# A change to a kernel

A Trainium2 kernel in raw Bass. Each change is traced through the code before it is run; then its result is given, and at the end why.

## The inputs

The reference program's inputs, by name, type and shape:

~~~text
L0_attn_query: float32 [1, 4096, 256]
L0_attn_Wq: float32 [256, 256]
L0_attn_bq: float32 [256]
L0_attn_Wk: float32 [256, 256]
L0_attn_bk: float32 [256]
L0_attn_Wv: float32 [256, 256]
L0_attn_bv: float32 [256]
L0_attn_Wo: float32 [256, 256]
L0_attn_bo: float32 [256]
L0_attn_gq: float32 [256]
L0_attn_betaq: float32 [256]
L0_attn_gk: float32 [256]
L0_attn_betak: float32 [256]
L0_attn_gv: float32 [256]
L0_attn_betav: float32 [256]
L0_attn_go: float32 [256]
L0_attn_betao: float32 [256]
L0_attn_scale: float32 []
L0_ffn_scale: float32 [256]
L0_ffn_centroids: float32 [8, 256]
L0_ffn_up_w: float32 [8, 256, 1024]
L0_ffn_down_w: float32 [8, 512, 256]
~~~

## The kernel

This version passes the check below. Parts that the changes do not touch are left out, as marked.

~~~python
from contextlib import ExitStack
import concourse.bass as bass
from concourse import mybir
ALU = mybir.AluOpType
ACT = mybir.ActivationFunctionType
AX = mybir.AxisListType
F32 = mybir.dt.float32
F32R = mybir.dt.float32r
BF16 = mybir.dt.bfloat16
I32 = mybir.dt.int32
U16 = mybir.dt.uint16
P = 128
N = 4096
D = 256
DC = D // P
NT = N // P
E = 8
HID = 512
HC = HID // P
ST = NT + E - 1
RING = 6
CH = 4
CT = CH * P
NCH = NT // CH
YW = 3 * D + E
ROWA = 2 * D + 2
RA = 12
LN_EPS = 1e-5
RMS_EPS = 1e-6
# ... lines 30 to 36 stand in the diff
    with ExitStack() as ctx:
        sem = lambda name: ctx.enter_context(nc.semaphore(name))
        block_arena = [(nc.sbuf_base + 63) // 64 * 64]
        def place(name, shape, dt, at=None):
            size = 4 if dt in (F32, F32R, I32) else 2
            for n in shape[1:]:
                size *= n
            size = (size + 31) // 32 * 32
            if at is None:
                at = block_arena[0]
                block_arena[0] += size
            return nc.alloc_sbuf_tensor_at(name, shape, dt, offset=at), at
        up_raw, at_up = place("up_raw", [P, E, DC, 2 * HID], F32)
        up_lo, _ = place("up_lo", [P, E, DC, 2 * HID], F32R, at=at_up)
        down_sb, at_down = place("down_sb", [P, E, HC, D], F32)
        v_sp, _ = place("v_sp", [P, NT, D], BF16, at=at_down)
        q_t, _ = place("q_t", [P, NCH, DC, CT], BF16, at=at_down + 2 * NT * D)
        w_raw, _ = place("w_raw", [P, 4, DC, D + 1], F32, at=at_down)
        w_ctr, _ = place("w_ctr", [P, 4, DC, D], F32, at=at_down + 8448)
        ctr, _ = place("ctr", [P, DC, D], F32, at=at_down + 16896)
        up_hi, at_hi = place("up_hi", [P, E, DC, 2 * HID], F32R)
        xs, _ = place("xs", [P, NT, D], F32, at=at_hi)
        q_sp, _ = place("q_sp", [P, RING, D], BF16, at=at_hi + 32768)
        k_sp, _ = place("k_sp", [P, RING, D], BF16, at=at_hi + 32768 + 2 * RING * D)
# ... lines 61 to 68 left out
        wo_hi, _ = place("wo_hi", [P, DC, D], F32R)
        wo_lo, _ = place("wo_lo", [P, DC, D], F32R)
        thr, at_thr = place("thr", [P, 4 * D], F32)
        b_row, at_brow = place("b_row", [P, 4 * D], BF16)
        b_pick, _ = place("b_pick", [P, P], BF16)
# ... lines 74 to 79 left out
        fs_row, _ = place("fs_row", [P, D], F32)
        cst, _ = place("cst", [P, C_END], BF16)
        ident16, _ = place("ident16", [P, P], BF16)
        ones16, _ = place("ones16", [P, P], BF16)
        at_w_end = block_arena[0]
        xn, at_xn = zip(*[place(f"xn{k}", [P, D + 2], F32) for k in range(4)])
        ident, _ = place("ident", [P, P], F32)
        mean_w, _ = place("mean_w", [P, P], F32, at=at_small + 4096)
        ones32, _ = place("ones32", [P, P], F32)
        zeros16, _ = place("zeros16", [P, CT], BF16, at=at_set)
        vec_raw, _ = place("vec_raw", [NV, P], F32, at=at_set + 1024)
        vc, _ = place("vc", [P, NV], F32)
        cen_raw, _ = place("cen_raw", [E, D], F32, at=at_set + 2048)
        cen_fs, _ = place("cen_fs", [E, D + 1], F32, at=at_set + 3072)
        fs_e, _ = place("fs_e", [E, D], F32, at=at_set + 4160)
        cen_t, _ = place("cen_t", [P, DC, E], F32, at=at_set + 5184)
        beta8, _ = place("beta8", [8, P], F32, at=at_set + 5248)
        sgn8, _ = place("sgn8", [8, P], BF16, at=at_set + 5760)
        lim8, _ = place("lim8", [8, 4, P], F32, at=at_set + 6016)
# ... lines 99 to 105 stand in the diff
        inv_var, _ = place("inv_var", [P, NT], F32)
        var_in, _ = place("var_in", [P, NT, 2], F32)
        inv_std, _ = place("inv_std", [P, NT, 2], F32)
        pv, _ = place("pv", [P, 2, 4], F32)
        nmr, _ = place("nmr", [P, NT], F32)
        ss, _ = place("ss", [P, NT, 4], F32)
        rs, _ = place("rs", [P, NT, 4], F32)
        ny, _ = place("ny", [P, E], F32)
        dots, _ = place("dots", [P, NT, E + 1], F32, at=at_small + 6912)
        ra, _ = place("ra", [P, NT, E], F32, at=at_xh[0])
        rb, _ = place("rb", [P, NT, E], F32, at=at_xh[1])
        hot, _ = place("hot", [P, NT, E], F32, at=at_xl[0])
        hot16, _ = place("hot16", [P, NT, E], BF16, at=at_small + 4608)
        eidx, _ = place("eidx", [P, E], F32)
        lev, _ = place("lev", [P, NT], F32)
        rt, _ = place("rt", [P, 4, NT], F32)
        r8, _ = place("r8", [P, 6, E], F32)
        col_no, _ = place("col_no", [P, P], F32)
        tile_base, _ = place("tile_base", [P, NT], F32)
        row_no, _ = place("row_no", [P, 1], F32)
        tile_no, _ = place("tile_no", [P, ST], F32)
        tcmp, _ = place("tcmp", [1, ST, E], F32, at=at_small + 5632)
        tex, _ = place("tex", [1, ST], F32)
        expert, _ = place("expert", [1, ST], I32)
        slot_id, _ = place("slot_id", [P, ST], I32)
        pool_passed, dve_passed = sem("pool_passed"), sem("dve_passed")
        sc16, _ = place("sc16", [P, D], BF16)
        sv_row, _ = place("sv_row", [P, D], F32, at=at_sq[0])
        m_f, _ = place("m_f", [P, D], F32, at=at_xl[1])
        m_hi, _ = place("m_hi", [P, D], BF16, at=at_sq[1])
        m_lo, _ = place("m_lo", [P, D], BF16, at=at_sq[1] + 2 * D)
        neg16, _ = place("neg16", [P, 2], BF16)
        thr2, _ = place("thr2", [P, 2], F32)
# ... lines 139 to 146 left out
        high_hot, _ = place("high_hot", [P, HT, ST], BF16, at=at_brow)
        assert 2 * HT * ST <= 6 * D and 4 * HT * ST <= 12 * D
        assert at_high[1] + 4 * HT * ST <= block_arena[0]
        slot_f, _ = place("slot_f", [P, ST], F32)
        over = [at_w]
        def over_weights(name, n, shape, dt=F32):
            made = []
# ... lines 154 to 165 left out
        bank = [ctx.enter_context(nc.psum_tensor(f"bank{k}", [P, 512], F32)) for k in range(8)]
        rows_a = nc.dram_tensor("rows_a", (N, ROWA), F32, kind="Internal").ap()
        lim_rows = nc.dram_tensor("lim_rows", (8, P), F32, kind="Internal").ap()
# ... lines 169 to 175 left out
        sum_rows = cst[:, C_SUM:C_END]
        ld_w = [sem(f"ld_w{p}") for p in range(4)]
        ld_c, ld_t, ld_b, x_loaded = sem("ld_c"), sem("ld_t"), sem("ld_b"), sem("x_loaded")
        x_copied, up_loaded, down_loaded = sem("x_copied"), sem("up_loaded"), sem("down_loaded")
        consts_set = sem("consts_set")
        vec_turned, w_turned, vec_kept, bias_mean = sem("vec_turned"), sem("w_turned"), sem("vec_kept"), sem("bias_mean")
        cols_made, sgn_rows, w_based, ctr_made, w_high = (sem("cols_made"), sem("sgn_rows"), sem("w_based"),
                                                         sem("ctr_made"), sem("w_high"))
        thr_kept, b_kept, cen_summed, w_split = sem("thr_kept"), sem("b_kept"), sem("cen_summed"), sem("w_split")
        ld_f, cen_scaled, cen_turned, cen_kept = sem("ld_f"), sem("cen_scaled"), sem("cen_turned"), sem("cen_kept")
        ld_eye, ld_vec, ld_beta, x_first = sem("ld_eye"), sem("ld_vec"), sem("ld_beta"), sem("x_first")
# ... lines 187 to 194 stand in the diff
        group_n, aggr_done, norm_n, sq_done = sem("group_n"), sem("aggr_done"), sem("norm_n"), sem("sq_done")
        out_n, neg_made, rows_clear = sem("out_n"), sem("neg_made"), sem("rows_clear")
        stats_done, rstd_done, xn_done, rms_put = sem("stats_done"), sem("rstd_done"), sem("xn_done"), sem("rms_put")
        xt_done, hi_done, lo_done = sem("xt_done"), sem("hi_done"), sem("lo_done")
        row_put = [sem(f"row_put{k}") for k in range(4)]
        qk_done, v_done, squared, rs_done = sem("qk_done"), sem("v_done"), sem("squared"), sem("rs_done")
        spiked, dots_done, var_n, st_n = sem("spiked"), sem("dots_done"), sem("var_n"), sem("st_n")
        ms_n = sem("ms_n")
        inv_n, nx_done, table_read = sem("inv_n"), sem("nx_done"), sem("table_read")
        sums_done, qt_done, qt_kept = sem("sums_done"), sem("qt_done"), sem("qt_kept")
        hot_done, ranks_done, pos_done, slot_hot, slots_summed, slots_made = (
            sem("hot_done"), sem("ranks_done"), sem("pos_done"), sem("slot_hot"), sem("slots_summed"), sem("slots_made"))
        m_done, cvec_done, sv_done = sem("m_done"), sem("cvec_done"), sem("sv_done")
        at_done, at_spiked, wo_done, wo_sq, wo_rs, s_made = (sem("at_done"), sem("at_spiked"), sem("wo_done"),
                                                            sem("wo_sq"), sem("wo_rs"), sem("s_made"))
        s_put = [sem(f"s_put{k}") for k in range(2)]
        got_a, got_s = ([sem(f"{name}{k}") for k in range(4)] for name in ("got_a", "got_s"))
        sent = [sem(f"sent{k}") for k in range(4)]
        ext_done, ext_kept, up_done, gate_done, act_done = (sem("ext_done"), sem("ext_kept"), sem("up_done"),
                                                          sem("gate_done"), sem("act_done"))
        up_high, up_ready, ext_high = sem("up_high"), sem("up_ready"), sem("ext_high")
        hid_high, d_high, d_low = sem("hid_high"), sem("d_high"), sem("d_low")
        eht_done, eht_kept, down_done, z_done, g_done, sg_done, o_done = (
            sem("eht_done"), sem("eht_kept"), sem("down_done"), sem("z_done"), sem("g_done"), sem("sg_done"), sem("o_done"))
        def after(eng, s, count):
            if not isinstance(count, int) or count > 0:
                eng.wait_ge(s, count)
        def tile_of(buffer, t):
            return buffer[:, bass.ds(t, 1), :].rearrange("p a n -> p (a n)")
        def chain(eng, s):
            count = [0]
            def step(ins):
                count[0] += 1
                ins.then_inc(s, 1)
                eng.wait_ge(s, count[0])
            return step
        block = ctx.enter_context(nc.Block())
        @block.sync
        def _(sp):
# ... lines 234 to 243 left out
            sp.dma_start(cst[:, :].bitcast(U16), consts).then_inc(ld_t, 16)
            def load_group(g):
                sp.wait_ge(x_loaded, 16 * g)
# ... lines 247 to 268 left out
                if c:
                    sp.wait_ge(s_made, CH * c)
                    sp.dma_start(rows_s[(c - 1) * CT:c * CT, :].rearrange("(t p) n -> p t n", p=P),
                                 s_out[(c - 1) % 2][:, :, :]).then_inc(s_put[(c - 1) % 2], 16)
# ... lines 273 to 280 stand in the diff
            pe.wait_ge(eye_kept, 1)
            pe.wait_ge(sgn_made, 1)
            for n in range(8):
                last = pe.matmul(bank[6 + n // 4][:, n % 4 * P:(n % 4 + 1) * P], ident16[0:8, n:n + 1].broadcast_to([8, P]),
# ... lines 285 to 307 left out
            def sums():
                pe.wait_ge(vec_kept, 1)
                pe.wait_ge(consts_set, 4)
                pe.matmul(bank[6][:, 8:16], mean_w[:, :], vc[:, B_:B_ + 8], start=True, stop=True)
                pe.wait_ge(sq_cen, 1)
                for c in range(DC):
                    last = pe.matmul(bank[6][:, 0:E], ones32[:, :], small[:, 64 + E * c:64 + E * c + E],
# ... lines 315 to 326 stand in the diff
                t, s = k + RA * i, k % 2
                pe.wait_ge(xn_done, t + 1)
                if k == 0:
                    pe.wait_ge(vec_kept, 1)
                    pe.wait_ge(cols_set, 2)
                after(pe, lo_done, t)
# ... lines 333 to 335 left out
            def project(k, i):
# ... lines 337 to 340 left out
                for to, c0, c1, done in ((qk_bank[k % 3], 0, 2 * D, qk_done), (v_bank[s], 2 * D, YW, v_done)):
                    if done is qk_done:
                        if k >= 3:
                            pe.wait_ge(spiked, 3 * (t - 2))
                    else:
                        if k == 0:
# ... lines 347 to 349 left out
                            pe.wait_ge(fs_kept, 1)
                        after(pe, dots_done, t - 1)
                    for n, (left, right) in enumerate(((x_hi, w_hi), (x_hi, w_lo), (x_lo, w_hi))):
                        for c in range(DC):
                            last = pe.matmul(to[:, 0:c1 - c0], left[s][:, c, :], right[:, c, c0:c1],
                                             start=(n == 0 and c == 0), stop=(n == 2 and c == DC - 1))
                    last.then_inc(done, 1)
# ... lines 357 to 363 stand in the diff
                pe.wait_ge(spiked, 3 * (t + 1))
                after(pe, qt_kept, t)
                for c in range(DC):
                    last = pe.transpose(qt_bank[:, 64 * c:64 * c + 64].bitcast(BF16),
# ... lines 368 to 373 left out
                pe.matmul(bank[6][:, D:2 * D], pick[:, bass.ds(4 * t, P)], tile_of(v_sp, t),
                          start=False, stop=False, skip_group_check=True).then_inc(sums_done, 1)
            def step_a(k, i):
                if k < NT:
                    transpose_x(k, i)
                if 0 <= k - 1 < NT:
# ... lines 380 to 385 stand in the diff
                                 ident[0:NV, FS_ + c:FS_ + c + 1].broadcast_to([NV, P]), vec_raw[:, :], start=True, stop=True)
            last.then_inc(fs_rows, 1)
            turn_centroids()
            centre(1, bank[2])
            step_a(0, 0)
            pe.wait_ge(cen_kept, 1)
            centre(2, bank[3])
            step_a(1, 0)
# ... lines 394 to 400 stand in the diff
                    step_a(k, i)
            def attend_near(c, h):
                ps, hs = bank[h], slice(h * P, (h + 1) * P)
                if c == 0:
                    pe.wait_ge(lo_done, NT)
                    after(pe, spiked, 3 * (NT - 1) * h)
# ... lines 407 to 416 left out
            def attend_sums(c, h):
                ps, hs = bank[h], slice(h * P, (h + 1) * P)
                pe.matmul(ps[:, :], sc16[:, hs], blk_tab[:, c * CT:(c + 1) * CT], start=False, stop=False)
                for part in (m_hi, m_lo):
                    last = pe.matmul(ps[:, :], part[:, hs], q_t[:, c, h, :], start=False,
                                     stop=(part is m_lo))
                last.then_inc(at_done, 1)
            def attend(c):
                for h in range(DC):
                    attend_near(c, h)
                    attend_sums(c, h)
# ... lines 428 to 438 stand in the diff
                    after(pe, s_made, CH * (c - 2) + 2 * pair + 2)
                    for n in range(2):
                        tl = 2 * pair + n
# ... lines 442 to 450 left out
            pe.matmul(bank[7][:, 0:D], sum_rows, sc16[:, :], start=True, stop=True).then_inc(sv_done, 1)
            pe.wait_ge(m_done, 2)
            pe.wait_ge(neg_made, 1)
# ... lines 454 to 551 left out
        def _(act):
            act.dma_start(vec_raw[:, :], vectors).then_inc(ld_vec, 16)
            act.dma_start(ident[:, :], eye).then_inc(ld_eye, 16)
            act.dma_start(beta8[:, :], vectors[BETA_:BETA_ + 8, :]).then_inc(ld_beta, 16)
            act.dma_start(cen_raw[:, :], centroids).then_inc(ld_c, 16)
            act.dma_start(fs_e[:, :], vectors[FS_:FS_ + DC, :].rearrange("a b -> (a b)").unsqueeze(0)
                          .broadcast_to([E, D])).then_inc(ld_f, 16)
            act.wait_ge(consts_set, 2)
# ... lines 560 to 566 stand in the diff
                    act.wait_ge(x_loaded, 16 * (k // 4 + RA // 4 * i + 1))
                if k >= 4:
                    act.wait_ge(xt_done, t - 3)
                    act.wait_ge(sq_done, t - 3)
                    act.wait_ge(row_put[k % 4], 16 * (k // 4 + RA // 4 * i))
                act.activation(xn[k % 4][:, 0:D], tile_of(xs, t), ACT.Identity, bias=nmr[:, bass.ds(t, 1)],
                               scale=inv_std[:, bass.ds(t, 1), 0:1].rearrange("p a b -> p (a b)")).then_inc(xn_done, 1)
            def base(p):
# ... lines 575 to 588 left out
            act.activation(fs_row[:, :], bank[5][:, 0:D], ACT.Copy).then_inc(fs_kept, 1)
            normalize(0, 0)
            act.wait_ge(cen_kept, 1)
            act.activation(w_hi[:, :, 3 * D:YW], cen_t[:, :, :], ACT.Copy).then_inc(w_high, 1)
# ... lines 593 to 599 stand in the diff
                    act.wait_ge(xt_done, t + 1)
                    act.activation(x_hi[s][:, :, :], xt_bank[:, 0:D].rearrange("p (c n) -> p c n", c=DC),
                                   ACT.Copy).then_inc(hi_done, 1)
                if k + 1 < NT:
                    normalize(k + 1, i)
                if k >= 1:
                    u, su = t - 1, (k - 1) % 2
                    act.wait_ge(qk_done, u + 1)
                    if k == 1:
                        act.wait_ge(table_read, 1)
                    for n in range(3):
                        if n == 2:
                            act.wait_ge(v_done, u + 1)
                        after(act, squared, 3 * (u - 1) + n + 1)
                        src = qk_bank[(k - 1) % 3][:, n * D:(n + 1) * D] if n < 2 else v_bank[su][:, 0:D]
                        act.activation(junk[n][:, :], src, ACT.Square,
                                       accum_out=tile_of(ss, u)[:, n:n + 1]).then_inc(squared, 1)
                    act.wait_ge(sq_done, u + 1)
                    after(act, nx_done, u)
                    act.activation(junk[3][:, :], sq[su][:, :], ACT.Square,
                                   accum_out=tile_of(dots, u)[:, E:E + 1]).then_inc(nx_done, 1)
            step_a(0, 0)
# ... lines 622 to 634 stand in the diff
                for pair in range(2):
                    act.wait_ge(wo_done, 2 * c + pair + 1)
                    for n in range(2):
                        m = 2 * pair + n
                        after(act, wo_sq, CH * (c - 1) + m + 1)
                        act.activation(junk[m][:, :], bank[2 + 2 * s + pair][:, n * D:(n + 1) * D], ACT.Square,
                                       accum_out=ss_out(c, m)).then_inc(wo_sq, 1)
            def ss_out(c, n):
                return ss[:, bass.ds(c * CH + n, 1), 3:4].rearrange("p a b -> p (a b)")
            def high_parts(e):
                for half in range(DC):
                    if e == E - 1:
# ... lines 647 to 656 stand in the diff
                if c == 3:
                    act.wait_ge(pos_done, 2)
                if c < NCH - 3:
                    high_parts(c + 2)
            def turned_high(k, i):
# ... lines 662 to 664 left out
                act.activation(e_xh[k % 2][:, :, :], bank[7][:, 0:D].rearrange("p (c n) -> p c n", c=DC),
                               ACT.Copy).then_inc(ext_high, 1)
# ... lines 667 to 669 left out
            def step_c(k, i):
# ... lines 671 to 675 left out
                if 0 <= k - 1 < ST:
# ... lines 677 to 679 left out
                    act.activation(d_hi[:, :, :], down_sb[:, bass.ds(e, 1), :, :].rearrange("p a c n -> p (a c) n"),
                                   ACT.Copy).then_inc(d_high, 1)
# ... lines 682 to 702 left out
        def _(dve):
            V = nc.vector
            step = chain(dve, dve_n)
            V.memset(zeros16[:, :], 0.0).then_inc(consts_set, 1)
            step(V.memset(ctr[:, :, :], 1.0 / D))
            for m, val in ((ones16, 1.0), (ones32, 1.0), (mean_w, 1.0 / D)):
                V.memset(m[:, :], val).then_inc(consts_set, 1)
            dve.wait_ge(ld_eye, 16)
            V.tensor_copy(ident16[:, :], ident[:, :]).then_inc(eye_kept, 1)
            dve.wait_ge(ld_vec, 16)
            gain8 = vec_raw[G_:G_ + 8, :]
            V.tensor_scalar(sgn8[:, :], gain8, 0.0, 2.0, ALU.is_ge, ALU.mult).then_inc(sgn_made, 1)
            for c in range(DC):
                last = V.tensor_tensor(ctr[:, c, c * P:(c + 1) * P], ctr[:, c, c * P:(c + 1) * P], ident[:, :], ALU.subtract)
            step(last)
            dve.wait_ge(vec_turned, 1)
            V.tensor_copy(vc[:, :], bank[4][:, 0:NV]).then_inc(vec_kept, 1)
            dve.wait_ge(vec_kept, 1)
# ... lines 721 to 754 stand in the diff
                V.tensor_tensor(x_lo[s][:, :, :], xt_bank[:, 0:D].rearrange("p (c n) -> p c n", c=DC),
                                x_hi[s][:, :, :].bitcast(F32), ALU.subtract).then_inc(lo_done, 1)
            def centred(p):
                dve.wait_ge(sgn_rows, p // 2 + 1)
                V.scalar_tensor_tensor(w_ctr[:, p, :, :],
                                       bank[6 + p // 2][:, p % 2 * D:(p % 2 + 1) * D].unsqueeze(1).broadcast_to([P, DC, D]),
                                       -1.0, ctr[:, :, :], ALU.add, ALU.mult).then_inc(ctr_made, 1)
            def weights_low(p, source):
                dve.wait_ge(w_high, p + 1 if p < 1 else p + 2)
                hi, lo = (w[:, :, p * D:(p + 1) * D] if p < 3 else o[:, :, :] for w, o in ((w_hi, wo_hi), (w_lo, wo_lo)))
                V.scalar_tensor_tensor(lo, source[:, :].rearrange("p (c n) -> p c n", c=DC), 1.0 if p < 3 else -1.0,
                                       hi.bitcast(F32), ALU.mult, ALU.subtract).then_inc(w_split, 1)
            centred(0)
# ... lines 768 to 781 stand in the diff
            V.tensor_tensor(small[:, 64:80], small[:, 48:64], small[:, 48:64], ALU.mult).then_inc(sq_cen, 1)
            weights_low(0, bank[1])
# ... lines 784 to 826 stand in the diff
                if k == 0 and n == 2:
                    dve.wait_ge(thr_kept, 16)
                r = tile_of(rs, t)
                source = qk_bank[k % 3][:, n * D:(n + 1) * D] if n < 2 else v_bank[s][:, 0:D]
                into = (q_sp[:, k % RING, :], k_sp[:, k % RING, :], tile_of(v_sp, t))[n]
                V.scalar_tensor_tensor(into, source,
                                       r[:, n:n + 1], thr[:, n * D:(n + 1) * D], ALU.mult, ALU.is_ge).then_inc(spiked, 1)
            def keep_dots(k, i):
                V.tensor_copy(tile_of(dots, k + RA * i)[:, 0:E], v_bank[k % 2][:, D:D + E]).then_inc(dots_done, 1)
            def keep_qt(k, i):
                t = k + RA * i
                dve.wait_ge(qt_done, t + 1)
# ... lines 839 to 881 stand in the diff
            dve.wait_ge(nx_done, NT)
            step(V.tensor_copy(sv_row[:, :], bank[7][:, 0:D]))
            step(V.scalar_tensor_tensor(m_f[:, :], bank[6][:, 0:D], 2.0, sv_row[:, :], ALU.mult, ALU.subtract))
            step(V.tensor_tensor(m_f[:, :].rearrange("p (c n) -> p c n", c=DC),
                                 m_f[:, :].rearrange("p (c n) -> p c n", c=DC),
                                 head.unsqueeze(1).broadcast_to([P, DC, P]), ALU.mult))
            step(V.tensor_copy(m_hi[:, :], m_f[:, :]))
            V.tensor_tensor(m_lo[:, :], m_f[:, :], m_hi[:, :], ALU.subtract).then_inc(m_done, 1)
# ... lines 890 to 895 left out
            dve.wait_ge(tables_made, 6)
# ... lines 897 to 900 left out
            def attention_spikes(k, i):
                c, s = k + 2 * i, k % 2
                after(dve, wo_done, 2 * (c - 1))
                for h in range(DC):
                    dve.wait_ge(at_done, DC * c + h + 1)
                    V.tensor_scalar(a_sp[s][:, h, :], bank[h][:, :], scale, thr2[:, h:h + 1], ALU.mult,
                                    ALU.is_ge).then_inc(at_spiked, 1)
# ... lines 908 to 1006 left out
            def step_c(k, i):
# ... lines 1008 to 1016 left out
                if 0 <= k - 1 < ST:
# ... lines 1018 to 1021 left out
                    V.tensor_tensor(e_hl[1 - b][:, :, :], bank[6][:, :].rearrange("p (c n) -> p c n", c=HC),
                                    e_hh[1 - b][:, :, :].bitcast(F32), ALU.subtract).then_inc(eht_kept, 1)
                if 0 <= k - 2 < ST:
# ... lines 1025 to 1029 left out
                    V.tensor_tensor(o[:, :], e_z[b][:, :], row_s[(k - 2) % 4][:, :], ALU.mult).then_inc(sg_done, 1)
                    dve.wait_ge(sg_done, s - 1)
                    V.tensor_tensor(o[:, :], o[:, :], row_a[(k - 2) % 4][:, D + 2:2 * D + 2], ALU.add).then_inc(o_done, 1)
                if k < ST:
                    dve.wait_ge(gate_done, s + 1)
                    dve.wait_ge(up_done, 2 * s + 2)
                    V.scalar_tensor_tensor(e_h[b][:, :], bank[0][:, :], row_a[k % 4][:, D + 1:D + 2], e_h[b][:, :],
                                           ALU.mult, ALU.mult).then_inc(act_done, 1)
# ... lines 1038 to 1045 left out
        def _(pool):
            G = nc.gpsimd
            step = chain(pool, pool_n)
            def held(s, count):
                after(pool, s, count)
                pool.sem_inc(pool_passed, 1)
            G.memset(eps3[:, :], D * LN_EPS)
            step(G.memset(half_neg[:, :, :], -0.5))
# ... lines 1054 to 1085 stand in the diff
                held(rs_done, t - 1)
                G.tensor_tensor(pv[:, s, 0:3], tile_of(ss, t)[:, 0:3], eps3[:, :], ALU.add).then_inc(norm_n, 1)
                held(norm_n, t + 1)
                halves = half_neg[:, :, :].rearrange("p a b -> p (a b)")[:, 0:3]
                G.tensor_tensor(tile_of(rs, t)[:, 0:3], pv[:, s, 0:3], halves, ALU.pow).then_inc(rs_done, 1)
            def scaled(k, i):
                t = k + 4 * i
# ... lines 1093 to 1122 stand in the diff
                    of = lambda buffer: buffer[:, bass.ds(c * CH + 2 * pair, 2), 3:4].rearrange("p a b -> p (a b)")
                    held(wo_sq, CH * c + 2 * pair + 2)
                    held(wo_rs, 2 * c + pair - 1)
                    G.tensor_tensor(pv[:, pair, 0:2], of(ss), eps3[:, 0:2], ALU.add).then_inc(out_n, 1)
                    held(out_n, 2 * c + pair + 1)
                    G.tensor_tensor(of(rs), pv[:, pair, 0:2], half_neg[:, 0, :], ALU.pow).then_inc(wo_rs, 1)
            def gather_a(s):
                after(pool, o_done, s - 3)
                G.indirect_dma_start(row_a[s % 4][:, :], None, rows_a,
                                     bass.IndirectOffsetOnAxis(ap=slot_id[:, s:s + 1], axis=0),
                                     bounds_check=N - 1, oob_is_err=False).then_inc(got_a[s % 4], 16)
            def gather_s(s):
                G.indirect_dma_start(row_s[s % 4][:, :], None, rows_s,
                                     bass.IndirectOffsetOnAxis(ap=slot_id[:, s:s + 1], axis=0),
                                     bounds_check=N - 1, oob_is_err=False).then_inc(got_s[s % 4], 16)
# ... lines 1138 to 1210 left out
    return bits(consts), bits(blocks.transpose(1, 0, 2, 3).reshape(P, N)), np.eye(P, dtype=np.float32)
# ... lines 1212 to 1230 left out
~~~

## The check

Each version is built for the chip and then run in the instruction-level simulator with its race detector on. The run must end, and the outputs must be finite and agree with the reference within bounds. A version can fail by a data race, a semaphore race, a deadlock, NaN or inf, wrong values, a read of memory that it has not written, or a refusal by the build. The simulator fills memory that was never written with NaN and refuses most reads of bytes that still belong to an earlier tile.

## Change 1, to the kernel above

~~~diff
--- before.py
+++ after.py
@@ -30,7 +30,14 @@
 G_, B_, BETA_, FS_, SCALE_ = 0, 8, 16, 24, 26
 NV = 27
 C_NEAR, C_TRI, C_PICK, C_SCAN, C_HEAD, C_SUM, C_END = 0, 384, 640, 896, 1024, 1152, 1280
-WARM = 6
+WARM = 8
+QUADS = 12
+GROUPS = QUADS // 2 + (NT - QUADS) // 4
+def group_of(t):
+    first = t // 2 * 2 if t < QUADS else t // 4 * 4
+    return (first // 2 if t < QUADS else first // 4 + 3), first, 2 if t < QUADS else 4
+STATS_AT = {0: (4,), 1: (5,), 2: (6,), 3: (7,), 4: (8,), 5: (9,), 6: (10,), 7: (11, 12), 8: (13, 14),
+            **{k: (k + 6,) for k in range(9, NT - 6)}}
 UP_AT = {7 * u // 4: u for u in range(2 * E)}
 DOWN_FREED = {1: (4,), 3: (5,), 5: (0, 6), 7: (1, 2, 3, 7)}
 def build(nc, x, wq, wk, wv, wo, vectors, centroids, up_w, down_w, consts, blocks, eye, out):
@@ -99,7 +106,7 @@
         small, _ = place("small", [P, 128], F32)
         b16, _ = place("b16", [P, 24], BF16)
         eps3, _ = place("eps3", [P, 3], F32)
-        half_neg, _ = place("half_neg", [P, 2, 2], F32)
+        half_neg, _ = place("half_neg", [P, 4, 2], F32)
         st6, _ = place("st6", [P, 4, 6], F32)
         mv2, _ = place("mv2", [P, 4, 2], F32)
         neg_mean, _ = place("neg_mean", [P, NT], F32)
@@ -187,8 +194,8 @@
         eye_kept, sgn_made, lim_made, lim_put, fs_rows, fs_kept, bo_rows, lim_n, sq_cen, cen_split = (
             sem("eye_kept"), sem("sgn_made"), sem("lim_made"), sem("lim_put"), sem("fs_rows"), sem("fs_kept"),
             sem("bo_rows"), sem("lim_n"), sem("sq_cen"), sem("cen_split"))
-        cols_set = sem("cols_set")
-        ny_kept = sem("ny_kept")
+        cols_set, gain_inv = sem("cols_set"), sem("gain_inv")
+        ny_kept, bias_n, pick_set = sem("ny_kept"), sem("bias_n"), sem("pick_set")
         sgn = small[:, 0:8]
         tables_made = sem("tables_made")
         dve_n, pool_n = sem("dve_n"), sem("pool_n")
@@ -273,8 +280,10 @@
         @block.tensor
         def _(pe):
             pe.wait_ge(consts_set, 1)
-            for n in range(WARM):
-                pe.matmul(bank[6][:, :], zeros16[:, 0:P], zeros16[:, :], start=True, stop=True)
+            def keep_warm(count):
+                for n in range(count):
+                    pe.matmul(bank[0][:, :], zeros16[:, 0:P], zeros16[:, :], start=True, stop=True)
+            keep_warm(WARM)
             pe.wait_ge(ld_vec, 16)
             pe.wait_ge(ld_eye, 16)
             pe.transpose(bank[4][0:P, 0:NV], vec_raw[:, :], ident[0:NV, 0:NV]).then_inc(vec_turned, 1)
@@ -315,12 +324,12 @@
                                      start=(c == 0), stop=(c == DC - 1))
                 last.then_inc(cen_summed, 1)
             def output_bias():
-                pe.wait_ge(cols_made, 1)
-                pe.wait_ge(ny_kept, 2)
+                pe.wait_ge(bias_n, 10)
+                pe.wait_ge(spiked, 3 * (NT - 2))
                 for n in range(DC):
                     for part in range(3):
                         at = 8 * part + 6 + n
-                        last = pe.matmul(bank[6][32 * part:32 * part + 32, n * P:(n + 1) * P],
+                        last = pe.matmul(bank[3][32 * part:32 * part + 32, n * P:(n + 1) * P],
                                          b16[:, at:at + 1].broadcast_to([P, 32]), ident16[:, :], start=True, stop=True)
                 last.then_inc(bo_rows, 1)
             def transpose_x(k, i):
@@ -357,7 +366,7 @@
             def accumulate(k, i):
                 t = k + RA * i
                 if k == 0:
-                    pe.wait_ge(b_kept, 1)
+                    pe.wait_ge(ny_kept, 2)
                     pe.matmul(bank[6][:, :], zeros16[:, 0:P], zeros16[:, :], start=True, stop=True)
                     pe.wait_ge(w_split, 4)
                     pe.wait_ge(ld_t, 16)
@@ -380,6 +389,7 @@
                     project(k - 1, i)
                 if 0 <= k - 3 < NT:
                     accumulate(k - 3, i)
+            keep_warm(2)
             centre(0, bank[1])
             for c in range(DC):
                 last = pe.matmul(bank[5][:, c * P:(c + 1) * P],
@@ -394,7 +404,6 @@
             sums()
             centre(3, bank[7])
             step_a(2, 0)
-            output_bias()
             step_a(3, 0)
             with pe.Fori(0, (NT - 8) // RA) as i:
                 for k in range(4, 4 + RA):
@@ -428,11 +437,15 @@
             for k in range(NT - 4, NT + 1):
                 step_a(k, 0)
             attend_near(0, 0)
+            output_bias()
             accumulate(NT - 2, 0)
             attend_near(0, 1)
             accumulate(NT - 1, 0)
             def project_out(c):
                 s = c % 2
+                if c == 0:
+                    pe.wait_ge(b_kept, 1)
+                    pe.wait_ge(pick_set, 1)
                 pe.wait_ge(at_spiked, DC * (c + 1))
                 for pair in range(2):
                     ps = bank[2 + 2 * s + pair]
@@ -560,7 +573,7 @@
             act.activation(junk[0][:, 0:1], ones16[:, 0:1], ACT.Silu).then_inc(table_read, 1)
             def normalize(k, i):
                 t = k + RA * i
-                act.wait_ge(rstd_done, k // 2 + RA // 2 * i + 1)
+                act.wait_ge(rstd_done, group_of(t)[0] + 1)
                 if k < 2:
                     act.wait_ge(x_first, 16)
                 else:
@@ -593,7 +606,7 @@
             weights_high(1, bank[2])
             def keep_output_bias():
                 act.wait_ge(bo_rows, 1)
-                act.activation(b_row[0:96, 3 * D:4 * D], bank[6][0:96, 0:D], ACT.Copy).then_inc(b_kept, 1)
+                act.activation(b_row[0:96, 3 * D:4 * D], bank[3][0:96, 0:D], ACT.Copy).then_inc(b_kept, 1)
             def step_a(k, i):
                 t, s = k + RA * i, k % 2
                 if k < NT:
@@ -622,13 +635,7 @@
             weights_high(2, bank[3])
             step_a(1, 0)
             weights_high(3, bank[7])
-            step_a(2, 0)
-            keep_output_bias()
-            step_a(3, 0)
-            with act.Fori(0, (NT - 8) // RA) as i:
-                for k in range(4, 4 + RA):
-                    step_a(k, i)
-            for k in range(NT - 4, NT + 1):
+            for k in range(2, NT + 1):
                 step_a(k, 0)
             def squares_out(k, i):
                 c, s = k + 2 * i, k % 2
@@ -647,10 +654,11 @@
                         act.wait_ge(at_done, DC * NCH // 2 * (half + 1))
                     act.activation(up_hi[:, e, half, :], up_raw[:, e, half, :], ACT.Copy,
                                    scale=vc[:, FS_ + half:FS_ + half + 1]).then_inc(up_high, 1)
-            act.wait_ge(stats_done, NT // 2)
+            act.wait_ge(stats_done, GROUPS)
             act.wait_ge(up_loaded, 16 * DC * E)
-            for e in range(2):
-                high_parts(e)
+            high_parts(0)
+            keep_output_bias()
+            high_parts(1)
             act.wait_ge(sums_done, NT)
             for c in range(NCH - 1):
                 squares_out(c % 2, c // 2)
@@ -721,34 +729,34 @@
             gain = vc[:, G_:G_ + 8]
             V.tensor_scalar(w_raw[:, 0:3, :, D:D + 1].rearrange("p a c n -> p (a c) n"), vc[:, B_:B_ + 6].unsqueeze(2),
                             -1.0, None, ALU.mult)
-            def stats(k, i, part):
-                t, two = k + RA * i, bass.ds(k // 2 * 2 + RA * i, 2)
-                m, v = (mv2[:, k % 4 // 2 * 2:k % 4 // 2 * 2 + 2, n] for n in range(2))
-                eps, ms = (var_in[:, two, n:n + 1].rearrange("p a b -> p (a b)") for n in range(2))
+            def stats(t, part):
+                group, first, size = group_of(t)
+                these, at = slice(first, first + size), first % 4
+                m, v = (mv2[:, at:at + size, n] for n in range(2))
+                eps, ms = (var_in[:, these, n:n + 1].rearrange("p a b -> p (a b)") for n in range(2))
+                last = t == first + size - 1
                 if part == 0:
-                    if k < 2:
+                    if t < 2:
                         dve.wait_ge(x_first, 16)
                     else:
-                        dve.wait_ge(x_loaded, 16 * (k // 4 + RA // 4 * i + 1))
-                    V.bn_stats(st6[:, k % 4, :], tile_of(xs, t)).then_inc(st_n, 1)
+                        dve.wait_ge(x_loaded, 16 * (t // 4 + 1))
+                    V.bn_stats(st6[:, t % 4, :], xs[:, t, :]).then_inc(st_n, 1)
                 if part == 1:
                     dve.wait_ge(st_n, t + 1)
                     dve.sem_inc(dve_passed, 1)
-                    V.bn_aggr(mv2[:, k % 4, :], st6[:, k % 4, :]).then_inc(aggr_done, 1)
-                if part == 2 and k % 2:
+                    V.bn_aggr(mv2[:, t % 4, :], st6[:, t % 4, :]).then_inc(aggr_done, 1)
+                if part == 2 and last:
                     dve.wait_ge(aggr_done, t + 1)
                     V.tensor_scalar(eps, v, LN_EPS, None, ALU.add).then_inc(var_n, 1)
-                    V.tensor_scalar(neg_mean[:, two], m, -1.0, None, ALU.mult)
-                if part == 3 and k % 2:
-                    dve.wait_ge(var_n, k // 2 + RA // 2 * i + 1)
-                    V.reciprocal(inv_var[:, two], eps).then_inc(inv_n, 1)
-                if part == 4 and k % 2:
-                    dve.wait_ge(inv_n, k // 2 + RA // 2 * i + 1)
-                    step_ms(V.tensor_tensor(ms, v, inv_var[:, two], ALU.mult), k, i)
+                    V.tensor_scalar(neg_mean[:, these], m, -1.0, None, ALU.mult)
+                if part == 3 and last:
+                    dve.wait_ge(var_n, group + 1)
+                    V.reciprocal(inv_var[:, these], eps).then_inc(inv_n, 1)
+                if part == 4 and last:
+                    dve.wait_ge(inv_n, group + 1)
+                    V.tensor_tensor(ms, v, inv_var[:, these], ALU.mult).then_inc(ms_n, 1)
+                    dve.wait_ge(ms_n, group + 1)
                     V.tensor_scalar(ms, ms, RMS_EPS, None, ALU.add).then_inc(stats_done, 1)
-            def step_ms(made, k, i):
-                made.then_inc(ms_n, 1)
-                dve.wait_ge(ms_n, k // 2 + RA // 2 * i + 1)
             def low_part(k, i):
                 t, s = k + RA * i, k % 2
                 dve.wait_ge(hi_done, t + 1)
@@ -768,14 +776,11 @@
             centred(1)
             for part in range(5):
                 for k in range(2):
-                    stats(k, 0, part)
+                    stats(k, part)
             centred(2)
-            dve.wait_ge(ld_beta, 16)
-            row_step = chain(dve, lim_n)
-            V.tensor_scalar(lim8[:, 1, :], beta8[:, :], -1.0 / 16, 1.0 / 16, ALU.mult, ALU.add)
-            V.tensor_scalar(lim8[:, 2, :], gain8, 0.0, 1e20 / 16, ALU.is_equal, ALU.mult)
-            row_step(V.scalar_tensor_tensor(lim8[:, 0, :], gain8, -1.0, gain8, ALU.mult, ALU.max))
-            row_step(V.tensor_scalar(lim8[:, 0, :], lim8[:, 0, :], 1e-30, None, ALU.max))
+            step(V.scalar_tensor_tensor(lim8[:, 0, :], gain8, -1.0, gain8, ALU.mult, ALU.max))
+            step(V.tensor_scalar(lim8[:, 0, :], lim8[:, 0, :], 1e-30, None, ALU.max))
+            V.reciprocal(lim8[:, 3, :], lim8[:, 0, :]).then_inc(gain_inv, 1)
             dve.wait_ge(cen_turned, 1)
             step(V.tensor_copy(small[:, 48:64], bank[3][:, 32:48]))
             V.tensor_copy(cen_t[:, :, :], bank[3][:, 0:16].rearrange("p (c n) -> p c n", c=DC)).then_inc(cen_kept, 1)
@@ -784,43 +789,53 @@
             dve.wait_ge(w_high, 2)
             V.tensor_tensor(w_lo[:, :, 3 * D:YW], cen_t[:, :, :], w_hi[:, :, 3 * D:YW].bitcast(F32),
                             ALU.subtract).then_inc(cen_split, 1)
-            row_step(V.reciprocal(lim8[:, 3, :], lim8[:, 0, :]))
-            row_step(V.tensor_tensor(lim8[:, 3, :], lim8[:, 1, :], lim8[:, 3, :], ALU.mult))
-            V.tensor_tensor(lim8[:, 3, :], lim8[:, 3, :], lim8[:, 2, :], ALU.subtract).then_inc(lim_made, 1)
-            centred(3)
-            for part in range(5):
-                for k in range(2, 4):
-                    stats(k, 0, part)
             weights_low(1, bank[2])
             low_part(0, 0)
+            for part in range(2):
+                for k in range(2, 4):
+                    stats(k, part)
             weights_low(2, bank[3])
-            def output_bias():
+            for part in range(2, 5):
+                for k in range(2, 4):
+                    stats(k, part)
+            centred(3)
+            def keep_sums():
                 dve.wait_ge(cen_summed, 1)
-                step(V.tensor_copy(small[:, 88:96], bank[6][:, 8:16]))
+                V.tensor_copy(small[:, 88:96], bank[6][:, 8:16])
                 V.tensor_copy(ny[:, :], bank[6][:, 0:E]).then_inc(ny_kept, 2)
+            def output_bias(part):
                 bm, bc = small[:, 104:108], small[:, 112:120]
-                step(V.tensor_scalar(sgn, gain, 0.0, 2.0, ALU.is_ge, ALU.mult))
-                step(V.tensor_scalar(sgn, sgn, -1.0, None, ALU.add))
-                step(V.tensor_tensor(bm, small[:, 88:96:2], small[:, 89:96:2], ALU.add))
-                step(V.tensor_tensor(bc.rearrange("p (a b) -> p a b", b=2),
-                                     vc[:, B_:B_ + 8].rearrange("p (a b) -> p a b", b=2),
-                                     bm.unsqueeze(2).broadcast_to([P, 4, 2]), ALU.subtract))
-                step(V.tensor_tensor(bc, bc, sgn, ALU.mult))
-                for part in range(3):
-                    last = V.tensor_copy(b16[:, 8 * part:8 * part + 8], bc)
-                    if part < 2:
-                        step(last)
-                        step(V.tensor_tensor(bc, bc, b16[:, 8 * part:8 * part + 8], ALU.subtract))
-                last.then_inc(cols_made, 1)
+                after(dve, bias_n, part)
+                if part == 0:
+                    made = V.tensor_scalar(sgn, gain, 0.0, 2.0, ALU.is_ge, ALU.mult)
+                elif part == 1:
+                    made = V.tensor_scalar(sgn, sgn, -1.0, None, ALU.add)
+                elif part == 2:
+                    dve.wait_ge(ny_kept, 2)
+                    made = V.tensor_tensor(bm, small[:, 88:96:2], small[:, 89:96:2], ALU.add)
+                elif part == 3:
+                    made = V.tensor_tensor(bc.rearrange("p (a b) -> p a b", b=2),
+                                           vc[:, B_:B_ + 8].rearrange("p (a b) -> p a b", b=2),
+                                           bm.unsqueeze(2).broadcast_to([P, 4, 2]), ALU.subtract)
+                elif part == 4:
+                    made = V.tensor_tensor(bc, bc, sgn, ALU.mult)
+                elif part in (5, 7, 9):
+                    at = 4 * (part - 5)
+                    made = V.tensor_copy(b16[:, at:at + 8], bc)
+                else:
+                    at = 4 * (part - 6)
+                    made = V.tensor_tensor(bc, bc, b16[:, at:at + 8], ALU.subtract)
+                made.then_inc(bias_n, 1)
             def put_rms(k, i):
                 t = k + RA * i
                 dve.wait_ge(xn_done, t + 1)
                 V.tensor_copy(xn[k % 4][:, D + 1:D + 2],
                               inv_std[:, bass.ds(t, 1), 1:2].rearrange("p a b -> p (a b)")).then_inc(rms_put, 1)
-            def shifts(k, i):
-                two = bass.ds(k + 2 + RA * i, 2)
-                dve.wait_ge(group_n, k // 2 + 2 + RA // 2 * i)
-                V.tensor_tensor(nmr[:, two], inv_std[:, two, 0:1].rearrange("p a b -> p (a b)"), neg_mean[:, two],
+            def shifts(t):
+                group, first, size = group_of(t)
+                these = slice(first, first + size)
+                dve.wait_ge(group_n, group + 1)
+                V.tensor_tensor(nmr[:, these], inv_std[:, these, 0:1].rearrange("p a b -> p (a b)"), neg_mean[:, these],
                                 ALU.mult).then_inc(rstd_done, 1)
             def spikes(k, i, n):
                 t, s = k + RA * i, k % 2
@@ -839,43 +854,35 @@
                 at = k % CH * P
                 V.tensor_copy(q_t[:, bass.ds(k // CH + RA // CH * i, 1), :, at:at + P].rearrange("p a c n -> p (a c) n"),
                               qt_bank[:, 0:P].bitcast(BF16).rearrange("p (c n) -> p c n", c=DC)).then_inc(qt_kept, 1)
-            def step_a(k, i, ahead):
+            def step_a(k):
                 if 0 < k < NT:
-                    low_part(k, i)
+                    low_part(k, 0)
                 if k < NT:
-                    put_rms(k, i)
-                if ahead:
-                    stats(k + 4, i, 0)
-                if ahead:
-                    stats(k + 4, i, 1)
+                    put_rms(k, 0)
+                for part in range(2):
+                    for t in STATS_AT.get(k, ()):
+                        stats(t, part)
+                if 0 <= k - 9 < 10:
+                    output_bias(k - 9)
                 if 0 <= k - 2 < NT:
-                    dve.wait_ge(rs_done, k - 1 + RA * i)
+                    dve.wait_ge(rs_done, k - 1)
                 for n in range(3):
                     if 0 <= k - 2 < NT:
-                        spikes(k - 2, i, (2, 0, 1)[n])
+                        spikes(k - 2, 0, (2, 0, 1)[n])
                         if n == 0:
-                            keep_dots(k - 2, i)
-                    if ahead:
-                        stats(k + 4, i, n + 2)
-                if k % 2 == 0 and 4 <= k + 2 < NT:
-                    shifts(k, i)
+                            keep_dots(k - 2, 0)
+                    for t in STATS_AT.get(k, ()):
+                        stats(t, n + 2)
+                if 4 <= k + 2 < NT and group_of(k + 2)[1] == k + 2:
+                    shifts(k + 2)
                 if 0 <= k - 3 < NT:
-                    keep_qt(k - 3, i)
-            step_a(0, 0, True)
-            step_a(1, 0, True)
-            output_bias()
+                    keep_qt(k - 3, 0)
+            for k in range(2):
+                step_a(k)
+            keep_sums()
             weights_low(3, bank[7])
-            step_a(2, 0, True)
-            step(V.memset(b_pick[:, :], 0.0))
-            for part in range(3):
-                last = V.memset(b_pick[32 * part:32 * part + 1, :], 1.0)
-            last.then_inc(consts_set, 1)
-            step_a(3, 0, True)
-            with dve.Fori(0, (NT - 8) // RA) as i:
-                for k in range(4, 4 + RA):
-                    step_a(k, i, True)
-            for k in range(NT - 4, NT + 3):
-                step_a(k, 0, False)
+            for k in range(2, NT + 3):
+                step_a(k)
             dve.wait_ge(sums_done, NT)
             V.tensor_copy(sc16[:, :], bank[6][:, D:2 * D]).then_inc(m_done, 1)
             dve.wait_ge(sv_done, 1)
@@ -1054,32 +1061,24 @@
             for k in range(4):
                 last = G.memset(xn[k][:, D:D + 1], 1.0)
             last.then_inc(cols_set, 1)
+            step(G.memset(b_pick[:, :], 0.0))
+            for part in range(3):
+                last = G.memset(b_pick[32 * part:32 * part + 1, :], 1.0)
+            last.then_inc(pick_set, 1)
             G.memset(cen_fs[:, D:D + 1], 0.0).then_inc(cols_set, 1)
             pool.wait_ge(ld_c, 16)
             pool.wait_ge(ld_f, 16)
             step(G.tensor_tensor(cen_fs[:, 0:D], cen_raw[:, :], fs_e[:, :], ALU.mult))
             G.tensor_tensor(cen_fs[:, 1:D], cen_fs[:, 1:D], cen_fs[:, 0:1].broadcast_to([E, D - 1]),
                             ALU.subtract).then_inc(cen_scaled, 1)
-            G.iota(col_no[:, :], [[1, P]], base=0, channel_multiplier=0,
-                   allow_small_or_imprecise_dtypes=True).then_inc(tables_made, 1)
-            G.iota(tile_base[:, :], [[P, NT]], base=-N, channel_multiplier=0,
-                   allow_small_or_imprecise_dtypes=True).then_inc(tables_made, 1)
-            G.iota(row_no[:, :], [[0, 1]], base=0, channel_multiplier=1,
-                   allow_small_or_imprecise_dtypes=True).then_inc(tables_made, 1)
-            G.iota(eidx[:, :], [[1, E]], base=E, channel_multiplier=0,
-                   allow_small_or_imprecise_dtypes=True).then_inc(tables_made, 1)
-            G.iota(lev[:, :], [[P, NT]], base=0, channel_multiplier=0,
-                   allow_small_or_imprecise_dtypes=True).then_inc(tables_made, 1)
-            G.iota(tile_no[:, :], [[1, ST]], base=0, channel_multiplier=0,
-                   allow_small_or_imprecise_dtypes=True).then_inc(tables_made, 1)
-            def inverse_stds(pair):
-                held(stats_done, pair + 1)
-                two = bass.ds(2 * pair, 2)
-                G.tensor_tensor(inv_std[:, two, :], var_in[:, two, :], half_neg[:, :, :], ALU.pow).then_inc(group_n, 1)
-                if isinstance(pair, int) and pair < 2:
-                    held(group_n, pair + 1)
-                    G.tensor_tensor(nmr[:, two], inv_std[:, two, 0:1].rearrange("p a b -> p (a b)"), neg_mean[:, two],
-                                    ALU.mult).then_inc(rstd_done, 1)
+            def inverse_stds(group, first, size):
+                held(stats_done, group + 1)
+                these = bass.ds(first, size)
+                G.tensor_tensor(inv_std[:, these, :], var_in[:, these, :], half_neg[:, 0:size, :], ALU.pow).then_inc(group_n, 1)
+                if isinstance(first, int) and first < 4:
+                    held(group_n, group + 1)
+                    G.tensor_tensor(nmr[:, these], inv_std[:, these, 0:1].rearrange("p a b -> p (a b)"),
+                                    neg_mean[:, these], ALU.mult).then_inc(rstd_done, 1)
             def norms(k, i):
                 t, s = k + 4 * i, k % 2
                 held(squared, 3 * (t + 1))
@@ -1093,30 +1092,22 @@
                 held(xn_done, t + 1)
                 held(nx_done, t - 1)
                 G.tensor_tensor(sq[k % 2][:, :], xn[k % 4][:, 0:D], fs_row[:, :], ALU.mult).then_inc(sq_done, 1)
-            def step_a(k, i, ahead):
+            def step_a(k, i):
                 if k >= 1:
                     norms(k - 1, i)
                 if k < NT:
                     scaled(k, i)
-                if ahead and k % 2 == 1:
-                    inverse_stds(k // 2 + 2 * i + 2)
-            inverse_stds(0)
-            pool.wait_ge(lim_made, 1)
-            pool.dma_start(lim_rows, lim8[:, 3, :]).then_inc(lim_put, 16)
-            inverse_stds(1)
-            pool.wait_ge(lim_put, 16)
-            pool.dma_start(thr[:, :], lim_rows.rearrange("a b -> (a b)").unsqueeze(0).broadcast_to([P, 4 * D])) \
-                .then_inc(thr_kept, 16)
-            pool.wait_ge(ld_t, 16)
-            G.tensor_scalar(neg16[:, :], sum_rows[:, 0:2], -16.0, None, ALU.mult).then_inc(neg_made, 1)
-            pool.wait_ge(fs_kept, 1)
-            for k in range(4):
-                step_a(k, 0, True)
-            with pool.Fori(0, NT // 4 - 3) as i:
-                for k in range(4, 8):
-                    step_a(k, i, True)
-            for k in range(NT - 8, NT + 1):
-                step_a(k, 0, k < NT - 4)
+            for k in range(QUADS - 4):
+                step_a(k, 0)
+                if k % 2 == 1:
+                    inverse_stds(*group_of(k + 3))
+            with pool.Fori(0, (NT - QUADS) // 4) as i:
+                for k in range(8, 12):
+                    step_a(k, i)
+                    if k == 9:
+                        inverse_stds(QUADS // 2 + i, QUADS + 4 * i, 4)
+            for k in range(NT - 4, NT + 1):
+                step_a(k, 0)
             def norms_out(k, i):
                 c = k + 2 * i
                 for pair in range(2):
~~~

### Trace

1. The diff, hunk by hunk.
 - Header: `WARM` 8, `QUADS` 12, `GROUPS`, `group_of`, `STATS_AT`.
 - `half_neg` becomes [P, 4, 2].
 - New semaphores `gain_inv`, `bias_n`, `pick_set`.
 - PE: `keep_warm` on bank 0, twice; `output_bias` moves to bank 3 and to after `attend_near(0, 0)`; `accumulate` waits `ny_kept`; `project_out(0)` waits `b_kept` and `pick_set`.
 - ACT: `normalize` waits by group; `keep_output_bias` reads bank 3 later; the loop is unrolled; `stats_done` waits for `GROUPS`.
 - DVE: `stats` by group; lim8 work cut down, ending in `gain_inv`; the `lim_made` chain removed; `keep_sums` plus a ten-part `output_bias`; `shifts(t)`; steps unrolled; `b_pick` memsets removed.
 - Pool, first hunk: `b_pick` memsets added, six iotas on `tables_made` removed, `inverse_stds(group, first, size)`.
 - Pool, second hunk: `inverse_stds(0)`, `inverse_stds(1)`, the `lim_made` wait, both limit DMAs, `neg16`, and the waits on `ld_t` and `fs_kept` removed; step loops rewritten.

2. Grouping. `GROUPS` = 6 + 20 // 4 = 11. `group_of(0)` = (0, 0, 2); `group_of(4)` = (2, 4, 2); `group_of(11)` = (5, 10, 2); `group_of(12)` = (6, 12, 4), since 12 // 4 + 3 = 6; `group_of(31)` = (10, 28, 4). The numbering is continuous and ends at 10, which agrees with `act.wait_ge(stats_done, GROUPS)`.

3. Statistics coverage. The prologue does tiles 0 to 3. `STATS_AT` gives 4 to 10 for k = 0 to 6, then 11, 12 and 13, 14 for k = 7, 8, and 15 to 31 for k = 9 to 25. Every tile occurs once and in order. `mv2[:, at:at + size, n]` with `at = first % 4` gives at = 0 or 2 for pairs and 0 for quads, within 4 slots. Closed.

4. Space. `half_neg` was 16 bytes per partition and becomes 32. `place` rounds both to 32, so no later address moves. The pool's `halves` still slices 3 of the now 8 values, all filled by `G.memset(half_neg[:, :, :], -0.5)`. The `half_neg[:, 0, :]` of `norms_out` is still [P, 2]. Closed.

5. Early PE work. `keep_warm(WARM)` writes bank 0 from `zeros16` after `consts_set` reaches 1, and all writers of these first steps are PE matmuls with `start=True`. The Trainium skill states in its PSUM page that matmul writes land in issue order. The first DVE or ACT reader of bank 0 waits on a transpose issued later. No fault is shown here.

6. DVE limit work. `lim8[:, 0, :]` is written by two `step` instructions, each waited, and `V.reciprocal(lim8[:, 3, :], ...)` then signals `gain_inv`. Who waits on `gain_inv`? No printed line does. That alone blocks nothing, since a compute instruction's increment that nobody waits for is harmless. It does suggest looking for the consumers of the limits.

7. Removed limit block. The removed pool lines were
 `pool.dma_start(lim_rows, lim8[:, 3, :]).then_inc(lim_put, 16)` and
 `pool.dma_start(thr[:, :], ...).then_inc(thr_kept, 16)`.
 The surviving wait is in `spikes`: `if k == 0 and n == 2: dve.wait_ge(thr_kept, 16)`. No added line increments `thr_kept`. Likewise `neg_made` is still awaited by `pe.wait_ge(neg_made, 1)`, and its increment on the `neg16` instruction is removed. `dve.wait_ge(tables_made, 6)` also survives while all six iotas that incremented it are gone. The diff adds no replacement for any of the three. Lines 1138 to 1210 are left out, but they are unchanged text lying after the pool's step loops.

8. First groups of the pool. The new body is
 `for k in range(QUADS - 4): step_a(k, 0)` followed by `if k % 2 == 1: inverse_stds(*group_of(k + 3))`.
 For k = 1 the argument is `group_of(4)` = (2, 4, 2); k = 3 gives (3, 6, 2); k = 5 gives (4, 8, 2); k = 7 gives (5, 10, 2). The Fori calls groups 6 + i with first = 12 + 4i for i = 0 to 4, which is 6 to 10. Who calls groups 0 and 1? The branch `if isinstance(first, int) and first < 4` exists for them, yet the two calls `inverse_stds(0)` and `inverse_stds(1)` are removed and no added line calls the function with first 0 or 2.

9. Follow tile 0. ACT's `normalize(0, 0)` runs `act.wait_ge(rstd_done, group_of(t)[0] + 1)`, a wait for `rstd_done` ≥ 1. The printed increments of `rstd_done` are the pool branch for first < 4, never entered, and DVE `shifts`. DVE calls `shifts(k + 2)` only under `4 <= k + 2 < NT`, so first in `step_a(2)` with t = 4, after `dve.wait_ge(group_n, 3)`.

10. Can DVE reach that point? Before its steps DVE runs `low_part(0, 0)`, which waits `hi_done` ≥ 1. ACT raises `hi_done` in its `step_a(0, 0)`, issued after `normalize(0, 0)`. ACT is stopped inside `normalize(0, 0)`, so DVE stops in `low_part(0, 0)`, before even the statistics of tiles 2 and 3.

11. Can the pool break it? Pool's `step_a(0, 0)` runs `scaled(0, 0)`, whose `held(xn_done, 1)` needs the activation behind ACT's wait. So the pool stops before its first `inverse_stds` call at k = 1. Even there `group_n` would need 3 where the first call gives 1. PE's `transpose_x(0, 0)` waits `xn_done` ≥ 1 and stops as well. ACT, DVE, pool and PE all wait, and no printed DMA changes `rstd_done`.

12. Could something else fail earlier? Before the stop, DVE does the vector copies, `centred(0)` to `centred(2)`, the stats of tiles 0 and 1, the lim8 steps and the centroid copies. `stats` still orders `st_n`, `aggr_done`, `var_n`, `inv_n` and `ms_n` by explicit waits: for group 0, `aggr_done` ≥ 2, then `var_n` ≥ 1, `inv_n` ≥ 1, `ms_n` ≥ 1. `gain8` is read after `ld_vec`. The pool's early `b_pick` memset is followed by a chained wait, and the three narrower memsets cover partitions 0, 32 and 64. No early race is shown. No PSUM operand moved to GpSimd.

13. Later places, not reached. `output_bias` on DVE runs ten parts at k = 9 to 18, with offsets 4 * (part - 5) = 0, 8, 16 for parts 5, 7, 9 and 4 * (part - 6) = 0, 8 for parts 6, 8. That totals `bias_n` = 10, as PE waits. The bank 3 move and `keep_output_bias` after `high_parts(0)` cannot matter before the stall.

14. Weighing. The missing `rstd_done` increments for groups 0 and 1 stop the first normalisation on every schedule. Behind them stand the missing `thr_kept`, `neg_made` and `tables_made` increments, each of which would also leave a wait unmet. All are the same kind of fault, and the first is certain and met before any output is written. The forecast is a hang: ACT waits for `rstd_done` ≥ 1 while DVE, pool and PE wait on ACT.

Verdict before the run: it deadlocks (chance of passing: 3 in 100).

### Result

The version deadlocked.

~~~text
DeadlockException: Deadlock detected!
simulate(): machine quiescent with 10 timeline(s) still parked — deadlock:
  Core 0: ACT waits for DVE, DVE waits for ACT.
  The program has branches, so an instruction said to be still to come may never run.
  Core 0: ACT is stuck at I-3017 (EventSemaphore, just before kernel.py:585): rstd_done (Sem161) is 0 and must be >= 1. DVE I-4197 (TensorTensor, kernel.py:838) would add 1, but comes 43 instructions after I-4123, where DVE is stuck; 8 more instructions would add to it.
  Core 0: DVE is stuck at I-4123 (TensorTensor, kernel.py:790): w_high (Sem122) is 1 and must be >= 2. ACT I-3020 (Activation, kernel.py:605) would add 1, but comes 2 instructions after I-3017, where ACT is stuck; 3 more instructions would add to it.
  Core 0: PL is stuck at I-5458 (EventSemaphore, just before kernel.py:1094): xn_done (Sem162) is 0 and must be >= 1. ACT I-3018 (Activation, kernel.py:585) would add 1, but comes 1 instruction after I-3017, where ACT is stuck; 31 more instructions would add to it.
  Core 0: PE is stuck at I-367 (EventSemaphore, just before kernel.py:343): xn_done (Sem162) is 0 and must be >= 1. ACT I-3018 (Activation, kernel.py:585) would add 1, but comes 1 instr
~~~

## Trying a fix

Steps 8 and 9 found it: ACT's `rstd_done` is 0, needs 1, because groups 0 and 1 are never called. DVE stops earlier than step 10 says, at `w_high` 1 of 2. The repair supplies both calls and the limits, `thr_kept`, `neg_made`, `tables_made` and `fs_kept` lines.

~~~diff
--- before.py
+++ after.py
@@ -1098,4 +1098,33 @@
                 if k < NT:
                     scaled(k, i)
+            inverse_stds(*group_of(0))
+            row_step = chain(pool, lim_n)
+            pool.wait_ge(ld_beta, 16)
+            row_step(G.tensor_scalar(lim8[:, 1, :], beta8[:, :], -1.0 / 16, 1.0 / 16, ALU.mult, ALU.add))
+            pool.wait_ge(gain_inv, 1)
+            row_step(G.tensor_scalar(lim8[:, 2, :], vec_raw[G_:G_ + 8, :], 0.0, 1e20 / 16, ALU.is_equal, ALU.mult))
+            row_step(G.tensor_tensor(lim8[:, 3, :], lim8[:, 1, :], lim8[:, 3, :], ALU.mult))
+            G.tensor_tensor(lim8[:, 3, :], lim8[:, 3, :], lim8[:, 2, :], ALU.subtract).then_inc(lim_made, 1)
+            pool.wait_ge(lim_made, 1)
+            pool.dma_start(lim_rows, lim8[:, 3, :]).then_inc(lim_put, 16)
+            inverse_stds(*group_of(2))
+            pool.wait_ge(lim_put, 16)
+            pool.dma_start(thr[:, :], lim_rows.rearrange("a b -> (a b)").unsqueeze(0).broadcast_to([P, 4 * D])) \
+                .then_inc(thr_kept, 16)
+            G.iota(col_no[:, :], [[1, P]], base=0, channel_multiplier=0,
+                   allow_small_or_imprecise_dtypes=True).then_inc(tables_made, 1)
+            G.iota(tile_base[:, :], [[P, NT]], base=-N, channel_multiplier=0,
+                   allow_small_or_imprecise_dtypes=True).then_inc(tables_made, 1)
+            G.iota(row_no[:, :], [[0, 1]], base=0, channel_multiplier=1,
+                   allow_small_or_imprecise_dtypes=True).then_inc(tables_made, 1)
+            G.iota(eidx[:, :], [[1, E]], base=E, channel_multiplier=0,
+                   allow_small_or_imprecise_dtypes=True).then_inc(tables_made, 1)
+            G.iota(lev[:, :], [[P, NT]], base=0, channel_multiplier=0,
+                   allow_small_or_imprecise_dtypes=True).then_inc(tables_made, 1)
+            G.iota(tile_no[:, :], [[1, ST]], base=0, channel_multiplier=0,
+                   allow_small_or_imprecise_dtypes=True).then_inc(tables_made, 1)
+            pool.wait_ge(ld_t, 16)
+            G.tensor_scalar(neg16[:, :], sum_rows[:, 0:2], -16.0, None, ALU.mult).then_inc(neg_made, 1)
+            pool.wait_ge(fs_kept, 1)
             for k in range(QUADS - 4):
                 step_a(k, 0)
~~~

Group 0 now follows `stats_done` 1 and releases ACT; group 1 follows `stats_done` 2, which DVE reaches without needing a later pool step. `gain_inv` comes before DVE's wait for `cen_turned`, so the pool's limit work closes no cycle. Risks are the build's acceptance of `is_equal` on GpSimd, later users of the shared `at_set` bytes, and a second fault in the regrouped statistics or the moved output bias. The order looks sound, so passing is more likely than not. Chance of passing: 77 in 100.

The patched version passed the check.

The run confirms the whole patch; it was not run on a chip. It cures the fault: the lines give each unmet wait a producer, and no check is loosened. No hunk was tested alone. It gives up little: `row_step` waits after the first limit instruction, though the second does not depend on it, and the pool stands idle at `lim_put` before its iotas. Those could instead be issued between the first limit DMA and that wait.

## Why change 1 failed

The deciding rule is in the code and the message: a wait needs an increment that does not lie behind it. Before the change, `inverse_stds(0)` and `inverse_stds(1)` stood ahead of the pool's steps. The first needed only the statistics of tiles 0 and 1, so it could release `normalize(0, 0)`. The second came after `lim_made` and the statistics of tiles 2 and 3, which DVE made behind its wait for `w_high` ≥ 2, so it needed ACT to be past `normalize(0, 0)`, which the first call allowed. The Trainium skill's hang guide lists unsatisfiable semaphore waits as a cause of hangs, so a chip would hang too; not run.

The trace in hindsight. The forecast was right, and step 8 decided it, with step 9 naming ACT's unmet wait.

Step 10 is false in "DVE stops in `low_part(0, 0)`": DVE stops earlier, at `dve.wait_ge(w_high, 2)`. ACT is still the engine it waits for.

Step 11 holds for pool and PE. The three waits that step 7 found without a producer were not reached; the patched version has all three producers. The `gain_inv` that step 6 found without a waiter gets one there.

Step 5 rested partly on left-out lines about bank 0. The failing run does not settle it, but the patched version keeps the same `keep_warm` lines and passes.

To carry over. When a change regroups work or rewrites a loop's start, list which calls handled the first groups and check that each surviving wait still has enough increments that do not depend on that same wait being passed.
